# A change to a kernel

A Trainium2 kernel in Tile for eight cores. Each change is traced through the code before it is run; then its result is given, and at the end why.

## The inputs

From the reference program:

~~~python
kernel_name = 'mk_seq_preln_d1_jaxref_r4_6d8ef3'
~~~

The reference program's inputs, by name, type and shape, before any split over the cores:

~~~text
L0_attn_x: bfloat16 [8, 512, 512]
L0_attn_Wq: bfloat16 [512, 512]
L0_attn_Wk: bfloat16 [128, 512]
L0_attn_Wv: bfloat16 [128, 512]
L0_attn_memory: bfloat16 [128, 128]
L0_attn_memory_norm: bfloat16 [128, 1]
L0_attn_memory_weight: bfloat16 [1]
L0_ffn_router_w: bfloat16 [16, 512]
L0_ffn_e_bias: bfloat16 [16]
L0_ffn_gate_up_proj: bfloat16 [16, 384, 512]
L0_ffn_down_proj: bfloat16 [16, 512, 192]
L0_ffn_shared_gate_w: bfloat16 [192, 512]
L0_ffn_shared_up_w: bfloat16 [192, 512]
L0_ffn_shared_down_w: bfloat16 [512, 192]
~~~

## The kernel

This version passes the check below.

~~~python
from concourse import bass, mybir
from concourse.masks import make_identity
BF = mybir.dt.bfloat16
F32 = mybir.dt.float32
U32 = mybir.dt.uint32
I32 = mybir.dt.int32
ALU = mybir.AluOpType
ACT = mybir.ActivationFunctionType
AX = mybir.AxisListType
ET = mybir.EngineType
PSUM = bass.MemoryType.PSUM
NST = 4
EPS = 1e-5
class Plan:
    def __init__(self, caps):
        self.tasks = []
        self.free = {r: [0.0] * n for r, n in caps.items()}
    def add(self, eng, dur, fn, deps=(), prio=0.0, acq=(), rel=(), lag=None):
        t = dict(eng=eng, dur=dur, fn=fn, deps=[d for d in deps if d is not None], prio=prio, acq=acq, rel=rel,
                 lag=lag, end=None, n=len(self.tasks))
        self.tasks.append(t)
        return t
    def order(self, lat=0.25):
        todo, clock, done = list(self.tasks), {}, []
        while todo:
            best = {}
            for t in todo:
                if any(d["end"] is None for d in t["deps"]) or any(len(self.free[r]) < t["acq"].count(r) for r in t["acq"]):
                    continue
                at = clock.get(t["eng"], 0.0)
                for d in t["deps"]:
                    gap = d["lag"] if d["lag"] is not None else (0.07 if d["eng"] == t["eng"] else lat)
                    at = max(at, d["end"] + gap)
                for r in t["acq"]:
                    at = max(at, sorted(self.free[r])[t["acq"].count(r) - 1])
                best.setdefault(t["eng"], []).append((at, t))
            e = min(best, key=lambda k: min(a for a, _ in best[k]))
            first = min(a for a, _ in best[e])
            at, t = min(((a, t) for a, t in best[e] if a <= first + 0.03), key=lambda v: (v[1]["prio"], v[1]["n"]))
            for r in t["acq"]:
                self.free[r].remove(min(self.free[r]))
            t["end"] = at + t["dur"]
            t["at"] = at
            clock[t["eng"]] = t["end"]
            for r in t["rel"]:
                self.free[r].append(t["end"] + lat)
            todo.remove(t)
            done.append(t)
        return done
def input_shard_spec():
    ax = ("core_a", "core_b", "hbm")
    return {
        "L0_attn_x": (ax, None, None),
        "L0_ffn_gate_up_proj": (ax, None, None),
        "L0_ffn_down_proj": (ax, None, None),
    }
def kernel(tc, ins, outs):
    nc = tc.nc
    out = outs[0]
    x = ins["L0_attn_x"]
    with (
        tc.tile_pool(name="const", bufs=1) as cp,
        tc.tile_pool(name="work", bufs=2) as wp,
        tc.tile_pool(name="psum", bufs=1, space=PSUM) as pp,
        tc.tile_pool(name="dram", bufs=1, space=bass.MemoryType.DRAM) as dp,
    ):
        _body(tc, nc, ins, out, x, cp, wp, pp, dp)
def _body(tc, nc, ins, out, x, cp, wp, pp, dp):
    V, S, G, T = nc.vector, nc.scalar, nc.gpsimd, nc.tensor
    Eg = [cp.tile([128, 8, 1024], BF, name=f"Eg{j}") for j in range(3)]
    Ed = [cp.tile([128, 8, 512], BF, name=f"Ed{j}") for j in range(3)]
    outg = [dp.tile([8, 128, 512], BF, name=f"outg{s}") for s in range(NST - 1)]
    outl = [cp.tile([128, 8, 256], BF, name=f"outl{s}") for s in range(2)]
    with (
        tc.collective(
            replica_groups=[list(range(8))],
            shared_outs=[t[:] for t in Eg + Ed] + [t[:, :, :] for t in outg] + [t[:] for t in outl],
            sems=7 + NST,
        ) as cc,
        tc.manual_schedule(engines={ET.PE, ET.Activation, ET.DVE, ET.Pool}),
    ):
        sp_cm = tc.tile_pool(name="stage", bufs=1)
        sp = sp_cm.__enter__()
        pools = {}
        xin = cp.tile([128, NST, 512], BF, name="xin")
        for h in range(2):
            nc.sync.dma_start(out=xin[:, 2 * h:2 * h + 2, :],
                              in_=x[0, h * 256:(h + 1) * 256, :].rearrange("(s p) f -> p s f", p=128))
        wkv = sp.tile([128, 2, 512], BF, name="wkv")
        nc.scalar.dma_start(out=wkv[:, 0, :], in_=ins["L0_attn_Wk"][:, :])
        nc.scalar.dma_start(out=wkv[:, 1, :], in_=ins["L0_attn_Wv"][:, :])
        wq = sp.tile([128, 4, 512], BF, name="wq")
        nc.sync.dma_start(out=wq[:], in_=ins["L0_attn_Wq"].rearrange("(q p) h -> p q h", p=128))
        gup = ins["L0_ffn_gate_up_proj"]
        dwn = ins["L0_ffn_down_proj"]
        GU = sp.tile([128, 6, 512], BF, name="GU")
        Dn = sp.tile([128, 2, 4, 128], BF, name="Dn")
        Dt = sp.tile([128, 4, 128], BF, name="Dt")
        for e in range(2):
            ge = gup[e].rearrange("(a r) h -> r a h", a=2)
            nc.sync.dma_start(out=GU[:, 2 * e:2 * e + 2, :], in_=ge[0:128])
            de = dwn[e].rearrange("(b p) i -> p b i", p=128)
            nc.sync.dma_start(out=Dn[:, e], in_=de[:, :, 0:128])
            nc.sync.dma_start(out=Dt[:, :, 64 * e:64 * e + 64], in_=de[:, :, 128:192])
        for e in range(2):
            ge = gup[e].rearrange("(a r) h -> r a h", a=2)
            nc.sync.dma_start(out=GU[64 * e:64 * e + 64, 4:6, :], in_=ge[128:192])
        dum = cp.tile([128, 1], F32, name="dum")
        V.memset(dum[:], 0.0)
        S.activation(out=dum[:], in_=dum[:], func=ACT.Exp)
        ident = cp.tile([128, 128], BF, name="ident")
        make_identity(nc, ident[:])
        id32 = cp.tile([128, 128], F32, name="id32")
        G.tensor_copy(out=id32[:], in_=ident[:])
        mhalf = cp.tile([128, 4], F32, name="mhalf")
        G.memset(mhalf[:], -0.5)
        ones = cp.tile([128, 128], BF, name="ones")
        V.memset(ones[:], 1.0)
        on32 = cp.tile([128, 128], F32, name="on32")
        V.memset(on32[:], 1.0)
        wkT = cp.tile([128, 4, 128], BF, name="wkT")
        pid_ = cp.tile([128, 1], I32, name="pid_")
        G.iota(pid_[:], pattern=[[0, 1]], base=0, channel_multiplier=1)
        V.tensor_scalar(out=pid_[:], in0=pid_[:], scalar1=16, scalar2=None, op0=ALU.bitwise_and)
        msk = cp.tile([128, 2], F32, name="msk")
        V.tensor_copy(out=msk[:, 1:2], in_=pid_[:])
        V.tensor_scalar(out=msk[:, 0:1], in0=msk[:, 1:2], scalar1=-0.0625, scalar2=1.0, op0=ALU.mult, op1=ALU.add)
        V.tensor_scalar(out=msk[:, 1:2], in0=msk[:, 1:2], scalar1=0.0625, scalar2=None, op0=ALU.mult)
        vA = cp.tile([128, 4, 8, 17], BF, name="vA")
        G.memset(vA[:, :, :, 16:17], 1.0)
        mwb = cp.tile([128, 1], BF, name="mwb")
        nc.sync.dma_start(out=mwb[:], in_=ins["L0_attn_memory_weight"][:].partition_broadcast(128))
        memM = cp.tile([128, 128], BF, name="memM")
        nc.sync.dma_start(out=memM[:], in_=ins["L0_attn_memory"][:, :])
        nrm = cp.tile([128, 1], BF, name="nrm")
        nc.sync.dma_start(out=nrm[:], in_=ins["L0_attn_memory_norm"][:, :])
        SG = sp.tile([128, 4, 512], BF, name="SG")
        G.memset(SG[64:128, 2:4, :], 0.0)
        SD = sp.tile([128, 4, 256], BF, name="SD")
        G.memset(SD[:, :, 192:256], 0.0)
        for a, nm in ((0, "L0_ffn_shared_gate_w"), (1, "L0_ffn_shared_up_w")):
            nc.sync.dma_start(out=SG[:, a, :], in_=ins[nm][0:128, :])
            nc.sync.dma_start(out=SG[0:64, 2 + a, :], in_=ins[nm][128:192, :])
        nc.sync.dma_start(out=SD[:, :, 0:192], in_=ins["L0_ffn_shared_down_w"].rearrange("(b p) i -> p b i", p=128))
        rw = sp.tile([128, 512], BF, name="rw")
        G.memset(rw[:], 0.0)
        nc.sync.dma_start(out=rw[0:16, :], in_=ins["L0_ffn_router_w"][:, :])
        ebb = cp.tile([128, 16], BF, name="ebb")
        nc.sync.dma_start(out=ebb[:], in_=ins["L0_ffn_e_bias"][:].partition_broadcast(128))
        iota = cp.tile([128, 4, 16], F32, name="iota")
        G.iota(iota[:], pattern=[[0, 4], [1, 16]], base=0, channel_multiplier=0, allow_small_or_imprecise_dtypes=True)
        TAGS = ["gu", "y", "gu", "S", "pv", "S"]
        tpi = [0]
        def tp_psum(tags):
            tpi[0] += 1
            tag = tags[tpi[0] % len(tags)]
            return pp.tile([128, 4, 128], BF, name="tp", tag=tag, bufs=1 if tag in ("y", "pv") else 2)
        def tp4(dst, srcs, eng, tags=TAGS):
            ps = tp_psum(tags)
            for i, s_ in enumerate(srcs):
                T.transpose(ps[:, i, :], s_, ident[:])
            if dst is None:
                return ps
            if eng is V:
                V.tensor_copy(out=dst, in_=ps[:])
            else:
                S.copy(out=dst, in_=ps[:])
        def blk(t, n=4):
            return [t[:, 128 * k:128 * (k + 1)] for k in range(n)]
        ksum = cp.tile([128, 2], F32, name="ksum")
        jnk = wp.tile([128, 2, 512], BF, name="P", bufs=6)
        def centre(a):
            S.activation(out=jnk[:, a, :], in_=wkv[:, a, :], func=ACT.Copy, scale=-1.0 / 512,
                         accum_out=ksum[:, a:a + 1])
            S.activation(out=wkv[:, a, :], in_=wkv[:, a, :], func=ACT.Identity, bias=ksum[:, a:a + 1])
        centre(0)
        xT = cp.tile([128, 4, 512], BF, name="xT")
        mv = cp.tile([128, NST, 2], F32, name="mv")
        ve = cp.tile([128, NST], F32, name="ve")
        rs = cp.tile([128, NST], F32, name="rs")
        def stat(st):
            bs = wp.tile([128, 6], F32, name="bs")
            V.bn_stats(out=bs[:], in_=xin[:, st, :])
            V.bn_aggr(out=mv[:, st, :], in_=bs[:])
        def rstd(h):
            V.tensor_scalar(out=ve[:, 2 * h:2 * h + 2], in0=mv[:, 2 * h:2 * h + 2, 1], scalar1=EPS, scalar2=None,
                            op0=ALU.add)
            G.tensor_tensor(out=rs[:, 2 * h:2 * h + 2], in0=ve[:, 2 * h:2 * h + 2], in1=mhalf[:, 0:2], op=ALU.pow)
        def xtp(st, eng):
            tp4(xT[:, :, st * 128:(st + 1) * 128], blk(xin[:, st, :]), eng)
        for st in range(NST):
            xtp(st, S)
        stat(0)
        stat(1)
        rstd(0)
        stat(2)
        psk = tp4(wkT[:], blk(wkv[:, 0, :]), V)
        stat(3)
        rstd(1)
        wqT = cp.tile([128, 4, 4, 128], BF, name="wqT")
        tp4(wqT[:, 0], blk(wq[:, 0, :]), V)
        Rd = wp.tile([128, 2, 128], F32, name="Rd", bufs=1)
        V.tensor_scalar(out=Rd[:, 0, :], in0=id32[:], scalar1=mv[:, 0, 0:1], scalar2=None, op0=ALU.mult)
        V.tensor_scalar(out=Rd[:, 1, :], in0=id32[:], scalar1=rs[:, 0:1], scalar2=None, op0=ALU.mult)
        Rh = wp.tile([128, NST, 128], BF, name="Rh", bufs=1)
        for st in range(NST):
            S.activation(out=Rh[:, st, :], in_=ident[:], func=ACT.Copy, scale=rs[:, st:st + 1])
        mscr = dp.tile([2, NST, 128], F32, name="mscr")
        mrs = cp.tile([128, 2, 512], F32, name="mrs")
        nc.sync.dma_start(out=mscr[0].rearrange("s p -> p s"), in_=mv[:, :, 0])
        nc.sync.dma_start(out=mscr[1].rearrange("s p -> p s"), in_=rs[:])
        for a in range(2):
            nc.sync.dma_start(out=mrs[:, a, 128:512],
                              in_=mscr[a, 1:4].rearrange("s p -> (s p)").partition_broadcast(128))
        kps = pp.tile([128, 512], F32, name="prj", tag="S", bufs=2)
        for k in range(4):
            T.matmul(kps[:], lhsT=wkT[:, k, :], rhs=xT[:, k, :], start=(k == 0), stop=(k == 3))
        rsb = wp.tile([128, 512], F32, name="rsb", bufs=1)
        centre(1)
        rps = pp.tile([128, 512], F32, name="rsp", tag="y")
        T.matmul(rps[:], lhsT=ones[:], rhs=Rh[:].rearrange("p s t -> p (s t)"), start=True, stop=True)
        S.copy(out=rsb[:], in_=rps[:])
        mps = pp.tile([128, 2, 128], F32, name="qb", tag="S", bufs=2)
        T.matmul(mps[:], lhsT=on32[:], rhs=Rd[:], start=True, stop=True)
        S.copy(out=mrs[:, :, 0:128], in_=mps[:])
        nws = cp.tile([128, 4], F32, name="nws")
        wps = pp.tile([128, 4], F32, name="wsq", tag="y")
        kT = cp.tile([128, 2, 512], BF, name="kT")
        def nws_mm(q):
            for k in range(4):
                T.matmul(wps[:, q:q + 1], lhsT=wqT[:, q, k, :], rhs=ones[:, 0:1], start=(k == 0), stop=(k == 3))
        def nws_ev(qs):
            S.activation(out=nws[:, qs], in_=wps[:, qs], func=ACT.Copy, scale=-1.0)
        def k_ev(e):
            V.scalar_tensor_tensor(out=kT[:, e, :], in0=kps[:], scalar=msk[:, e:e + 1], in1=rsb[:], op0=ALU.mult,
                                   op1=ALU.mult)
        state = {}
        def q_mm(st, qs=(0, 1, 2, 3)):
            ss = slice(st * 128, (st + 1) * 128)
            if ("qp", st) not in state:
                state[("qp", st)] = pp.tile([128, 4, 128], F32, name="q", tag="gu", bufs=2)
            ps = state[("qp", st)]
            for q in qs:
                for k in range(4):
                    T.matmul(ps[:, q, :], lhsT=wqT[:, q, k, :], rhs=xT[:, k, ss], start=(k == 0), stop=(k == 3))
        def q_c(st, qs):
            ps = state[("qp", st)]
            ss = slice(st * 128, (st + 1) * 128)
            if qs[0] == 0:
                state[("qc", st)] = wp.tile([128, 4, 128], F32, name="qc", bufs=1)
                state[("qT", st)] = wp.tile([128, 4, 128], BF, name="qT")
            qc = state[("qc", st)]
            for q in qs:
                V.scalar_tensor_tensor(out=qc[:, q, :], in0=mrs[:, 0, ss], scalar=nws[:, q:q + 1], in1=ps[:, q, :],
                                       op0=ALU.mult, op1=ALU.add)
            n = len(qs)
            V.tensor_tensor(out=state[("qT", st)][:, qs[0]:qs[0] + n, :], in0=qc[:, qs[0]:qs[0] + n, :],
                            in1=mrs[:, 1:2, ss].to_broadcast([128, n, 128]), op=ALU.mult)
        def q_32(st):
            qc = state.pop(("qc", st))
            q32 = wp.tile([128, 4, 128], F32, name="q32", bufs=1)
            G.tensor_tensor(out=q32[:], in0=qc[:], in1=mrs[:, 1:2, st * 128:(st + 1) * 128].to_broadcast([128, 4, 128]),
                            op=ALU.mult)
            state[("q32", st)] = q32
        def sig_min(st):
            mn = wp.tile([128, 4, 128], F32, name="mn", bufs=1)
            V.tensor_scalar(out=mn[:], in0=state[("q32", st)][:], scalar1=0.0, scalar2=None, op0=ALU.min)
            state[("mn", st)] = mn
        def sig_act(st):
            mn = state[("mn", st)]
            e0 = wp.tile([128, 4, 128], F32, name="e0", bufs=1)
            S.activation(out=e0[:], in_=mn[:], func=ACT.Exp)
            S.activation(out=mn[:], in_=mn[:], func=ACT.Tanh, scale=0.5)
            state[("e0", st)] = e0
        def sig_u(st):
            mn = state[("mn", st)]
            V.scalar_tensor_tensor(out=mn[:], in0=state[("e0", st)][:], scalar=1.0, in1=mn[:], op0=ALU.add,
                                   op1=ALU.mult)
        def sig_s(st):
            e0 = state[("e0", st)]
            G.tensor_tensor(out=e0[:], in0=state[("mn", st)][:], in1=e0[:], op=ALU.subtract)
        def sig_fin(st):
            mn = state.pop(("mn", st))
            e0 = state.pop(("e0", st))
            q32 = state.pop(("q32", st))
            V.scalar_tensor_tensor(out=mn[:], in0=e0[:], scalar=3.0, in1=mn[:], op0=ALU.add, op1=ALU.mult)
            V.scalar_tensor_tensor(out=q32[:], in0=mn[:], scalar=0.5, in1=q32[:], op0=ALU.mult, op1=ALU.max)
            sgh = wp.tile([128, 4, 128], BF, name="sgh", bufs=1)
            V.tensor_copy(out=sgh[:], in_=q32[:])
            state[("sg", st)] = (sgh, q32)
        def sig_lo(st):
            sgh, sg = state[("sg", st)]
            sgl = wp.tile([128, 4, 128], BF, name="sgl", bufs=1)
            G.tensor_tensor(out=sgl[:], in0=sg[:], in1=sgh[:], op=ALU.subtract)
            state[("sgl", st)] = sgl
        def xa_den(st):
            sgh, sg = state[("sg", st)]
            dn = pp.tile([128, 4], F32, name="dn", tag="gu", bufs=2)
            for q in range(4):
                T.matmul(dn[:, q:q + 1], lhsT=sg[:, q, :], rhs=nrm32[:], start=True, stop=True)
            state[("dn", st)] = dn
        def xa_rd(st):
            rd = wp.tile([128, 4], F32, name="rd")
            V.reciprocal(out=rd[:], in_=state.pop(("dn", st))[:])
            V.tensor_scalar(out=rd[:], in0=rd[:], scalar1=wv[:, 0:1], scalar2=None, op0=ALU.mult)
            state[("rd", st)] = rd
        def xa_num(st):
            sgh, sg = state.pop(("sg", st))
            sgl = state.pop(("sgl", st))
            ps = pp.tile([128, 4, 128], F32, name="nm", tag="gu", bufs=2)
            for q in range(4):
                T.matmul(ps[:, q, :], lhsT=sgh[:, q, :], rhs=memM[:], start=True, stop=False)
                T.matmul(ps[:, q, :], lhsT=sgl[:, q, :], rhs=memM[:], start=False, stop=True)
            state[("nm", st)] = ps
        def xa_fin(st):
            ps = state.pop(("nm", st))
            rd = state.pop(("rd", st))
            xa = wp.tile([128, 512], F32, name="xa")
            for q in range(4):
                V.scalar_tensor_tensor(out=xa[:, 128 * q:128 * (q + 1)], in0=ps[:, q, :],
                                       scalar=rd[:, q:q + 1], in1=xin[:, st, 128 * q:128 * (q + 1)],
                                       op0=ALU.mult, op1=ALU.add)
            state[("xa", st)] = xa
        def qk(st, i, halves=(0, 1)):
            q, e = i // 2, i % 2
            qT = state[("qT", st)]
            sp = {h: pp.tile([128, 2, 512], F32, name="S", tag="S", bufs=2) for h in halves}
            for tt in range(4):
                for m in range(4):
                    if m // 2 not in sp:
                        continue
                    rows = slice(32 * m, 32 * m + 32)
                    T.matmul(sp[m // 2][:, m % 2, tt * 128:(tt + 1) * 128], lhsT=kT[rows, e, tt * 128:(tt + 1) * 128],
                             rhs=qT[rows, q, :], start=True, stop=True, tile_position=(32 * m, 0))
            state.setdefault(("S", st, i), {}).update(sp)
            state.setdefault(("P", st, i), [])
        def ex(st, i, half):
            P = wp.tile([128, 2, 512], BF, name="P", bufs=6)
            S.activation(out=P[:], in_=state[("S", st, i)][half][:], func=ACT.Exp, scale=0.25)
            state[("P", st, i)].append(P)
        def pv(st, i):
            q, e = i // 2, i % 2
            Ps = state.pop(("P", st, i))
            if e == 0:
                state["pv"] = pp.tile([128, 8, 17], F32, name="pv", tag="pv")
            pvt = state["pv"]
            for m in range(4):
                h = 2 * m + e
                for tt in range(4):
                    T.matmul(pvt[:, h, :], lhsT=Ps[m // 2][:, m % 2, tt * 128:(tt + 1) * 128], rhs=vA[:, tt, h, :],
                             start=(tt == 0), stop=(tt == 3))
            if e == 1:
                state[("pvt", st, q)] = pvt
        def pv_ev(st, q):
            pvt = state.pop(("pvt", st, q))
            if q == 0:
                state[("x2", st)] = wp.tile([128, 512], F32, name="x2", bufs=3)
            rc = wp.tile([128, 8, 1], F32, name="rc")
            V.reciprocal(out=rc[:], in_=pvt[:, :, 16:17])
            fs = slice(128 * q, 128 * (q + 1))
            V.tensor_tensor(out=state[("x2", st)][:, fs].rearrange("p (h d) -> p h d", h=8), in0=pvt[:, :, 0:16],
                            in1=rc[:].to_broadcast([128, 8, 16]), op=ALU.mult)
        def x2_add(st):
            x2 = state[("x2", st)]
            V.tensor_tensor(out=x2[:], in0=x2[:], in1=state.pop(("xa", st))[:], op=ALU.add)
            bs = wp.tile([128, 6], F32, name="bs")
            V.bn_stats(out=bs[:], in_=x2[:])
            m2 = wp.tile([128, 2], F32, name="m2")
            V.bn_aggr(out=m2[:], in_=bs[:])
            v2 = wp.tile([128, 1], F32, name="v2")
            V.tensor_scalar(out=v2[:], in0=m2[:, 1:2], scalar1=EPS, scalar2=None, op0=ALU.add)
            state[("ln2", st)] = (m2, v2)
        def ln_pow(st):
            m2, v2 = state[("ln2", st)]
            r2 = wp.tile([128, 1], F32, name="r2")
            G.tensor_tensor(out=r2[:], in0=v2[:], in1=mhalf[:, 0:1], op=ALU.pow)
            state[("r2", st)] = r2
        def ln_n(st):
            x2 = state[("x2", st)]
            m2, _ = state.pop(("ln2", st))
            r2 = state.pop(("r2", st))
            nh = wp.tile([128, 512], BF, name="nh", bufs=1)
            V.tensor_scalar(out=nh[:], in0=x2[:], scalar1=m2[:, 0:1], scalar2=r2[:, 0:1], op0=ALU.subtract,
                            op1=ALU.mult)
            n32 = wp.tile([128, 512], F32, name="n32", bufs=1)
            V.tensor_scalar(out=n32[:], in0=x2[:], scalar1=m2[:, 0:1], scalar2=r2[:, 0:1], op0=ALU.subtract,
                            op1=ALU.mult)
            nl = wp.tile([128, 512], BF, name="nl", bufs=1)
            V.tensor_tensor(out=nl[:], in0=n32[:], in1=nh[:], op=ALU.subtract)
            state[("n", st)] = (nh, nl)
        def x2_tp(st):
            nh, nl = state.pop(("n", st))
            ps = pp.tile([128, 8, 128], BF, name="x2tp", tag="gu", bufs=2)
            for i, src in enumerate((nh, nl)):
                for k in range(4):
                    T.transpose(ps[:, 4 * i + k, :], src[:, 128 * k:128 * (k + 1)], ident[:])
            state[("tp", st)] = ps
        def x2_ev(st):
            x2T = pools["w2"].tile([128, 8, 128], BF, name="x2T")
            V.tensor_copy(out=x2T[:], in_=state.pop(("tp", st))[:])
            state[("x2T", st)] = x2T
        def lg_mm(st):
            x2T = state[("x2T", st)]
            lg = pp.tile([128, 16], F32, name="lg", tag="gu", bufs=2)
            for i in range(8):
                T.matmul(lg[:], lhsT=x2T[:, i, :], rhs=rT[:, i % 4, 0:16], start=(i == 0), stop=(i == 7))
            state[("lg", st)] = lg
        def lg_tanh(st):
            th = wp.tile([128, 16], F32, name="th")
            S.activation(out=th[:], in_=state.pop(("lg", st))[:], func=ACT.Tanh, scale=0.5)
            state[("th", st)] = th
        def topk(st):
            th = state.pop(("th", st))
            sc = wp.tile([128, 16], F32, name="sc")
            V.tensor_scalar(out=sc[:], in0=th[:], scalar1=0.5, scalar2=0.5, op0=ALU.mult, op1=ALU.add)
            sel = wp.tile([128, 16], F32, name="sel")
            V.tensor_tensor(out=sel[:], in0=sc[:], in1=eb32[:], op=ALU.add)
            mx = wp.tile([128, 8], F32, name="mx")
            ix = wp.tile([128, 8], U32, name="ix")
            V.max_with_indices(out_max=mx[:], out_indices=ix[:], in_=sel[:])
            ixf = wp.tile([128, 4, 1], F32, name="ixf")
            V.tensor_copy(out=ixf[:, :, 0], in_=ix[:, 0:4])
            eq = wp.tile([128, 4, 16], F32, name="eq", bufs=1)
            V.tensor_tensor(out=eq[:], in0=iota[:], in1=ixf[:].to_broadcast([128, 4, 16]), op=ALU.is_equal)
            mk = wp.tile([128, 16], F32, name="mk")
            V.tensor_reduce(out=mk[:], in_=eq[:].rearrange("p a b -> p b a"), axis=AX.X, op=ALU.add)
            cm = wp.tile([128, 16], F32, name="cm")
            sm = wp.tile([128, 1], F32, name="sm")
            V.scalar_tensor_tensor(out=cm[:], in0=mk[:], scalar=1.0, in1=sc[:], op0=ALU.mult, op1=ALU.mult,
                                   accum_out=sm[:])
            V.tensor_scalar(out=sm[:], in0=sm[:], scalar1=1e-20, scalar2=None, op0=ALU.add)
            rr = wp.tile([128, 1], F32, name="rr")
            V.reciprocal(out=rr[:], in_=sm[:])
            cw = cws[st % 2]
            V.tensor_scalar(out=cw[:, 0:16].rearrange("p (j r) -> p r j", j=2),
                            in0=cm[:].rearrange("p (r j) -> p r j", j=2), scalar1=rr[:, 0:1], scalar2=0.5,
                            op0=ALU.mult, op1=ALU.mult)
        def c_tp(st):
            cps = pp.tile([128, 128], BF, name="ctp", tag="gu", bufs=2)
            T.transpose(cps[:], cws[st % 2][:], ident[:])
            state[("ctp", st)] = cps
        def c_ev(st):
            cs = wp.tile([16, 128], BF, name="cs")
            V.tensor_copy(out=cs[:], in_=state.pop(("ctp", st))[0:16, :])
            scr = dp.tile([16, 128], BF, name=f"scr{st}")
            nc.sync.dma_start(out=scr[:, :], in_=cs[:])
            cb = pools["w2"].tile([128, 24, 128], BF, name="cb")
            for j in range(2):
                nc.sync.dma_start(out=cb[:, 8 * j:8 * j + 8, :], in_=scr[8 * j:8 * j + 8, :].partition_broadcast(128))
            nc.sync.dma_start(out=cb[0:64, 16:24, :], in_=scr[0:8, :].partition_broadcast(64))
            nc.sync.dma_start(out=cb[64:128, 16:24, :], in_=scr[8:16, :].partition_broadcast(64))
            state[("cb", st)] = cb
        NBU = 8
        shw = [cp.tile([128, 3, 4, 128], BF, name=f"shw{j}") for j in range(2)]
        pairs = []
        for j in range(2):
            f = shw[j][:].rearrange("p a b c -> p (a b c)")
            pairs.append((f[:, 0:1024], f[:, 1024:1536], None))
        for j in range(3):
            for R in range(8):
                pairs.append((Eg[j][:, R, :], Ed[j][:, R, :], j * 8 + R))
        NB = len(pairs) // 2
        def moe_gu(st, b):
            x2T = state[("x2T", st)]
            gu = pp.tile([128, 2, 2, 128], F32, name="gu", tag="gu", bufs=2)
            for a in range(2):
                for i in range(2):
                    w = pairs[2 * b + i][0]
                    for k in range(4):
                        T.matmul(gu[:, i, a, :], lhsT=w[:, a * 512 + k * 128:a * 512 + (k + 1) * 128],
                                 rhs=x2T[:, k, :], start=(k == 0), stop=(k == 3))
            state[("gu", st, b)] = gu
        def moe_t(st, b):
            tt_ = pools["w2"].tile([128, 2, 128], BF, name="tt", bufs=3)
            S.activation(out=tt_[:], in_=state[("gu", st, b)][:, :, 0, :], func=ACT.Tanh, scale=0.5)
            state[("t", st, b)] = tt_
        def moe_A(st, b):
            gu = state.pop(("gu", st, b))
            A = pools["w2"].tile([128, 2, 128], BF, name="A", bufs=2)
            V.scalar_tensor_tensor(out=A[:], in0=state.pop(("t", st, b))[:], scalar=1.0, in1=gu[:, :, 0, :],
                                   op0=ALU.add, op1=ALU.mult)
            B = pools["w2"].tile([128, 2, 128], BF, name="B", bufs=NBU)
            V.tensor_tensor(out=B[:], in0=A[:], in1=gu[:, :, 1, :], op=ALU.mult)
            state[("B", st, b)] = B
        def moe_h(st, b):
            B = state.pop(("B", st, b))
            h = pools["w2"].tile([128, 2, 128], BF, name="h", bufs=14)
            ci = pairs[2 * b][2]
            if ci is None:
                V.tensor_scalar(out=h[:], in0=B[:], scalar1=0.5, scalar2=None, op0=ALU.mult)
            else:
                V.tensor_tensor(out=h[:], in0=B[:], in1=state[("cb", st)][:, ci:ci + 2, :], op=ALU.mult)
            state[("h", st, b)] = h
        def moe_dn(st, b, cs=slice(0, 512), last=True):
            if b == 0:
                state[("y", st, cs.start)] = pp.tile([128, 512], F32, name="y", tag="pv" if cs.start else "y")
            y = state[("y", st, cs.start)]
            h = state.pop(("h", st, b)) if last else state[("h", st, b)]
            for i in range(2):
                T.matmul(y[:, cs], lhsT=h[:, i, :], rhs=pairs[2 * b + i][1][:, cs], start=(b == 0 and i == 0),
                         stop=(b == NB - 1 and i == 1))
        def moe_out(st, cs=slice(0, 512)):
            o = pools["w2"].tile([128, 512], BF, name="o", bufs=1)
            V.tensor_tensor(out=o[:, cs], in0=state.pop(("y", st, cs.start))[:, cs], in1=state[("x2", st)][:, cs],
                            op=ALU.add)
            state[("o", st)] = o
        def moe_send(st, cs=slice(0, 512)):
            o = state.pop(("o", st))
            rows = slice(st * 128, (st + 1) * 128)
            if st < NST - 1:
                og = outg[st][:, :, :]
                inc = cc.remote_dma_broadcast_einops(og, o[:], remote_sem=cc.sems[6 + st], repeat="R p f -> S R p f")
                cc.wait_inc(cc.sems[6 + st], inc, acquire=[og])
                for r in range(0, 8, 2):
                    nc.sync.dma_start(out=out[r:r + 2, rows, :], in_=outg[st][r:r + 2, :, :])
            else:
                hf = cs.start // 256
                sem = cc.sems[6 + st + hf]
                inc = cc.remote_dma_broadcast_einops(outl[hf][:], o[:, cs], remote_sem=sem, repeat="R p f -> S p R f")
                cc.wait_inc(sem, inc, acquire=[outl[hf][:]])
                nc.sync.dma_start(out=out[:, rows, cs].rearrange("r p f -> p r f"), in_=outl[hf][:])
        nws_mm(0)
        nws_ev(slice(0, 1))
        q_mm(0, (0,))
        k_ev(0)
        q_c(0, [0])
        for q in range(1, 4):
            tp4(wqT[:, q], blk(wq[:, q, :]), (S, V, S)[q - 1], ["gu", "pv"])
        k_ev(1)
        qk(0, 0)
        for q in range(1, 4):
            nws_mm(q)
        q_mm(0, (1, 2, 3))
        nws_ev(slice(1, 4))
        ex(0, 0, 0)
        ex(0, 0, 1)
        q_c(0, [1, 2, 3])
        wvT = cp.tile([128, 4, 128], BF, name="wvT")
        wt = cp.tile([128, 1], F32, name="wt")
        wv = cp.tile([128, 1], F32, name="wv")
        w1m = cp.tile([128, 1], F32, name="w1m")
        vsc = cp.tile([128, NST], F32, name="vsc")
        nrm32 = cp.tile([128, 1], F32, name="nrm32")
        eb32 = cp.tile([128, 16], F32, name="eb32")
        cws = [cp.tile([128, 128], BF, name=f"cw{i}") for i in range(2)]
        rT = cp.tile([128, 4, 128], BF, name="rT")
        mines = [cp.tile([128, 3, 4, 128], BF, name=f"mine{j}") for j in range(3)]
        def w_tanh():
            S.activation(out=wt[:], in_=mwb[:], func=ACT.Tanh, scale=0.5)
        def w_prep():
            V.tensor_scalar(out=wv[:], in0=wt[:], scalar1=0.5, scalar2=0.5, op0=ALU.mult, op1=ALU.add)
            V.tensor_scalar(out=w1m[:], in0=wt[:], scalar1=-0.5, scalar2=0.5, op0=ALU.mult, op1=ALU.add)
            V.tensor_scalar(out=vsc[:], in0=rs[:], scalar1=w1m[:, 0:1], scalar2=None, op0=ALU.mult)
            V.tensor_copy(out=nrm32[:], in_=nrm[:])
            V.tensor_copy(out=eb32[:], in_=ebb[:])
        def v_mm(tts):
            if "psv" not in state:
                state["psv"] = pp.tile([128, 4, 128], F32, name="prjv", tag="y")
            psv = state["psv"]
            for tt in tts:
                for k in range(4):
                    T.matmul(psv[:, tt, :], lhsT=xT[:, k, tt * 128:(tt + 1) * 128], rhs=wvT[:, k, :],
                             start=(k == 0), stop=(k == 3))
        def v_ev():
            psv = state.pop("psv")
            for tt in range(4):
                V.tensor_scalar(out=vA[:, tt, :, 0:16], in0=psv[:, tt, :].rearrange("p (h d) -> p h d", h=8),
                                scalar1=vsc[:, tt:tt + 1], scalar2=None, op0=ALU.mult)
        MO = 120
        HALF = 12
        PVO = 20
        P = Plan({"S": 2, "gu": 2, "y": 1, "pv": 1, "P": 3, "h": 14, "x2": 3, "cb": 2, "xT": 2, "xa": 2, "qT": 2,
                  "q32": 1, "sg": 1, "n": 1, "o": 1, "Bu": NBU})
        A_ = P.add
        def tptask(dst, srcs, tag, prio, deps=(), d=0.3):
            box = []
            def pe():
                ps = pp.tile([128, 4, 128], BF, name="tp", tag=tag, bufs=1 if tag in ("y", "pv") else 2)
                for i, s_ in enumerate(srcs):
                    T.transpose(ps[:, i, :], s_, ident[:])
                box.append(ps)
            a = A_("PE", d, pe, deps, prio, acq=(tag,))
            a["stage"] = True
            return A_("DVE", 0.34, lambda: V.tensor_copy(out=dst, in_=box[0][:]), [a], prio, rel=(tag,))
        A_("ACT", 1.8, None, (), -100)
        wv1 = A_("ACT", 0.1, w_tanh, (), -80)
        wv2 = A_("DVE", 0.4, w_prep, [wv1], -80)
        tv = tptask(wvT[:], blk(wkv[:, 1, :]), "gu", -50)
        v1 = A_("PE", 0.55, lambda: v_mm((0, 1)), [tv], -50, acq=("y",))
        v1 = A_("PE", 0.55, lambda: v_mm((2, 3)), [v1], -50)
        v2 = A_("DVE", 1.05, v_ev, [v1, wv2], -50, rel=("y",))
        A_("Pool", 0.3, lambda: [G.memset(t[:], 0.0) for t in cws], (), 5)
        wsend, dma_prev = {}, None
        for j in range(3):
            m_ = mines[j]
            tg = [tptask(m_[:, a], blk(GU[:, 2 * j + a, :]), "gu", 30 + 10 * j) for a in range(2)]
            srcs = [Dn[:, j, b, :] for b in range(4)] if j < 2 else [Dt[:, b, :] for b in range(4)]
            td = tptask(m_[:, 2], srcs, "gu", 31 + 10 * j)
            def send(j=j, d=0):
                m2_ = mines[j][:].rearrange("p a b c -> p (a b c)")
                dst, src = ((Eg[j], m2_[:, 0:1024]), (Ed[j], m2_[:, 1024:1536]))[d]
                inc = cc.remote_dma_broadcast_einops(dst[:], src, remote_sem=cc.sems[2 * j + d],
                                                     repeat="R p f -> S p R f")
                cc.wait_inc(cc.sems[2 * j + d], inc, acquire=[dst[:]])
            sg_ = A_("Pool", 0.1, send, tg, 30 + 10 * j)
            sd_ = A_("Pool", 0.1, lambda j=j: send(j, 1), [td, sg_], 31 + 10 * j)
            g_ = A_("DMA", 6.0, None, [sg_], 30 + 10 * j, lag=2.0)
            d_ = A_("DMA", 3.0, None, [sd_], 31 + 10 * j, lag=2.0)
            wsend[j] = (g_, d_)
        shd = {}
        for j in range(2):
            for a in range(3):
                srcs = blk(SG[:, 2 * j + a, :]) if a < 2 else [SD[:, b, 128 * j:128 * (j + 1)] for b in range(4)]
                shd[j, a] = tptask(shw[j][:, a], srcs, "gu", 45 + j)
        trT = tptask(rT[:], blk(rw[:]), "gu", 44)
        qT, xaD = [None] * NST, [None] * NST
        mrD = A_("DMA", 0.1, None, (), -100, lag=8.0)
        for st in range(NST):
            pr = -60 + 100 * st if st else 45
            if st:
                a = A_("PE", 0.55, lambda st=st: q_mm(st, (0, 1)), [], pr, acq=("gu", "qT"))
                a = A_("PE", 0.55, lambda st=st: q_mm(st, (2, 3)), [a], -30)
                qT[st] = A_("DVE", 1.65, lambda st=st: q_c(st, [0, 1, 2, 3]), [a, mrD], -1, acq=("q32",),
                            rel=("gu",))
            a = A_("Pool", 1.15, lambda st=st: q_32(st), [qT[st]], pr, acq=("sg",))
            a = A_("DVE", 0.34, lambda st=st: sig_min(st), [a], pr)
            a = A_("ACT", 1.05, lambda st=st: sig_act(st), [a], pr - 1)
            a = A_("DVE", 0.61, lambda st=st: sig_u(st), [a], pr)
            a = A_("Pool", 1.25, lambda st=st: sig_s(st), [a], pr)
            a = A_("DVE", 1.85, lambda st=st: sig_fin(st), [a], pr, rel=("q32",) if st else ())
            dn = A_("PE", 0.25, lambda st=st: xa_den(st), [a], pr, acq=("gu",))
            r_ = A_("DVE", 0.2, lambda st=st: xa_rd(st), [dn, wv2], pr, rel=("gu",))
            lo = A_("Pool", 1.15, lambda st=st: sig_lo(st), [a], pr)
            nm = A_("PE", 0.53, lambda st=st: xa_num(st), [lo, dn], pr, acq=("gu",))
            xaD[st] = A_("DVE", 1.05, lambda st=st: xa_fin(st), [nm, r_], pr, acq=("xa",), rel=("gu", "sg"))
        prev_pv = pqk = pg = ph = None
        for st in range(NST):
            evs = []
            for i in range(8):
                n = 8 * st + i
                pr = 10 + 12.5 * n
                if 0 < n < HALF:
                    a = A_("PE", 0.5, lambda st=st, i=i: qk(st, i, (0,)), [qT[st], pqk], pr, acq=("S",))
                    e0 = A_("ACT", 0.91, lambda st=st, i=i: ex(st, i, 0), [a], pr, acq=("P",), rel=("S",))
                    a = A_("PE", 0.5, lambda st=st, i=i: qk(st, i, (1,)), [a], pr, acq=("S",))
                    e1 = A_("ACT", 0.91, lambda st=st, i=i: ex(st, i, 1), [a, e0], pr, rel=("S",))
                    pqk = a
                elif n:
                    a = A_("PE", 0.6, lambda st=st, i=i: qk(st, i), [qT[st], pqk], pr, acq=("S", "S"))
                    e0 = A_("ACT", 0.91, lambda st=st, i=i: ex(st, i, 0), [a], pr, acq=("P",), rel=("S",))
                    e1 = A_("ACT", 0.91, lambda st=st, i=i: ex(st, i, 1), [a, e0], pr, rel=("S",))
                    pqk = a
                else:
                    e1 = A_("ACT", 0.0, None, [], -99, acq=("P", ))
                p_ = A_("PE", 0.42, lambda st=st, i=i: pv(st, i), [e1, v2, prev_pv], pr + PVO,
                        acq=("pv",) if i % 2 == 0 else (), rel=("P",))
                prev_pv = p_
                if i % 2:
                    evs.append(A_("DVE", 0.33, lambda st=st, q=i // 2: pv_ev(st, q), [p_], -10, rel=("pv",),
                                  acq=("x2",) if i == 1 else ()))
            P0 = -5
            a = A_("DVE", 1.4, lambda st=st: x2_add(st), evs + [xaD[st]], P0, rel=("xa", "qT") if st else ("xa",))
            a = A_("Pool", 0.5, lambda st=st: ln_pow(st), [a], P0)
            a = A_("DVE", 1.3, lambda st=st: ln_n(st), [a], P0, acq=("n",))
            a = A_("PE", 0.55, lambda st=st: x2_tp(st), [a], P0, acq=("gu",))
            x2t = A_("DVE", 0.6, lambda st=st: x2_ev(st), [a], P0, acq=("xT",), rel=("gu", "n"))
            a = A_("PE", 0.25, lambda st=st: lg_mm(st), [x2t, trT], P0, acq=("gu",))
            a = A_("ACT", 0.07, lambda st=st: lg_tanh(st), [a], P0, rel=("gu",))
            a = A_("DVE", 1.2, lambda st=st: topk(st), [a], P0)
            a = A_("PE", 0.1, lambda st=st: c_tp(st), [a], P0, acq=("gu",))
            a = A_("DVE", 0.13, lambda st=st: c_ev(st), [a], P0, acq=("cb",), rel=("gu",))
            a = A_("DMA", 0.03, None, [a], P0, lag=2.2)
            cbD = A_("DMA", 2.4, None, [a], P0, lag=2.2)
            pd = None
            for b in range(NB):
                pr = 60 + MO + 100 * st + 100 * b / NB
                wg, wd = [], []
                for i in range(2):
                    pi = 2 * b + i
                    if pi < 2:
                        wg += [shd[pi, 0], shd[pi, 1]]
                        wd += [shd[pi, 2]]
                    else:
                        j = (pi - 2) // 8
                        wg.append(wsend[j][0])
                        wd.append(wsend[j][1])
                g = A_("PE", 1.06, lambda st=st, b=b: moe_gu(st, b), [x2t, pg] + wg, pr, acq=("gu", "Bu"))
                t = A_("ACT", 0.27, lambda st=st, b=b: moe_t(st, b), [g], -2)
                B = A_("DVE", 0.74, lambda st=st, b=b: moe_A(st, b), [t], 0, rel=("gu",))
                fin = st == NST - 1
                h = A_("DVE", 0.2, lambda st=st, b=b: moe_h(st, b), [B, ph] + ([cbD] if b else []), -0.5, acq=("h",),
                       rel=("Bu",))
                pg, ph = g, h
                cs = slice(0, 256) if fin else slice(0, 512)
                pd = A_("PE", 0.27 if fin else 0.53, lambda st=st, b=b, cs=cs, fin=fin: moe_dn(st, b, cs, not fin),
                        [h, pd] + wd, pr - 20, acq=("y",) if b == 0 else (),
                        rel=(() if fin else ("h",)) + (("cb", "xT") if b == NB - 1 else ()))
            o = A_("DVE", 0.33 if fin else 0.6, lambda st=st, cs=cs: moe_out(st, cs), [pd], -20, acq=("o",),
                   rel=("y",) + (() if fin else ("x2",)))
            A_("Pool", 0.1, lambda st=st, cs=cs: moe_send(st, cs), [o], -20, rel=("o",))
        cs = slice(256, 512)
        for b in range(NB):
            pd = A_("PE", 0.27, lambda b=b: moe_dn(NST - 1, b, cs, True), [pd], 2000, acq=("pv",) if b == 0 else ())
        o = A_("DVE", 0.33, lambda: moe_out(NST - 1, cs), [pd], -20, acq=("o",))
        A_("Pool", 0.1, lambda: moe_send(NST - 1, cs), [o], -20)
        seq = P.order()
        print("PLAN", max(t["end"] for t in seq), {e: round(sum(t["dur"] for t in seq if t["eng"] == e), 1) for e in ("PE", "ACT", "DVE", "Pool", "DMA")})
        last = max(i for i, t in enumerate(seq) if t.get("stage"))
        for i, t in enumerate(seq):
            if t["fn"] is not None:
                t["fn"]()
            if i == last:
                sp_cm.__exit__(None, None, None)
                w2_cm = tc.tile_pool(name="work2", bufs=2)
                pools["w2"] = w2_cm.__enter__()
        w2_cm.__exit__(None, None, None)
~~~

## The check

Each version is built for the chip and then run in the instruction-level simulator with its race detector on. The run must end, and the outputs must be finite and agree with the reference within bounds. A version can fail by a data race, a semaphore race, a deadlock, NaN or inf, wrong values, a read of memory that it has not written, or a refusal by the build. The simulator fills memory that was never written with NaN and refuses most reads of bytes that still belong to an earlier tile. Tile gives a tile its slot at its first write; tiles of one tag take their slots in the order in which the code first writes them, while other ready work may be reordered; a deadlock over slots is found when the kernel is built.

## Change 1, to the kernel above

~~~diff
--- before.py
+++ after.py
@@ -70,12 +70,13 @@
     Eg = [cp.tile([128, 8, 1024], BF, name=f"Eg{j}") for j in range(3)]
     Ed = [cp.tile([128, 8, 512], BF, name=f"Ed{j}") for j in range(3)]
     outg = [dp.tile([8, 128, 512], BF, name=f"outg{s}") for s in range(NST - 1)]
+    okA = cp.tile([128, 8, 4], F32, name="okA")
     outl = [cp.tile([128, 8, 256], BF, name=f"outl{s}") for s in range(2)]
     with (
         tc.collective(
             replica_groups=[list(range(8))],
-            shared_outs=[t[:] for t in Eg + Ed] + [t[:, :, :] for t in outg] + [t[:] for t in outl],
-            sems=7 + NST,
+            shared_outs=[t[:] for t in Eg + Ed] + [t[:, :, :] for t in outg] + [t[:] for t in outl] + [okA[:]],
+            sems=8 + NST,
         ) as cc,
         tc.manual_schedule(engines={ET.PE, ET.Activation, ET.DVE, ET.Pool}),
     ):
@@ -126,6 +127,10 @@
         V.tensor_copy(out=msk[:, 1:2], in_=pid_[:])
         V.tensor_scalar(out=msk[:, 0:1], in0=msk[:, 1:2], scalar1=-0.0625, scalar2=1.0, op0=ALU.mult, op1=ALU.add)
         V.tensor_scalar(out=msk[:, 1:2], in0=msk[:, 1:2], scalar1=0.0625, scalar2=None, op0=ALU.mult)
+        rcs = cp.tile([128, NST, 32], F32, name="rcs")
+        okM = cp.tile([128, 4], F32, name="okM")
+        okf = cp.tile([128, 1], F32, name="okf")
+        oki = cp.tile([128, 1], I32, name="oki")
         vA = cp.tile([128, 4, 8, 17], BF, name="vA")
         G.memset(vA[:, :, :, 16:17], 1.0)
         mwb = cp.tile([128, 1], BF, name="mwb")
@@ -355,11 +360,73 @@
             pvt = state.pop(("pvt", st, q))
             if q == 0:
                 state[("x2", st)] = wp.tile([128, 512], F32, name="x2", bufs=3)
-            rc = wp.tile([128, 8, 1], F32, name="rc")
-            V.reciprocal(out=rc[:], in_=pvt[:, :, 16:17])
+            rc = rcs[:, st, 8 * q:8 * q + 8].rearrange("p (h o) -> p h o", o=1)
+            V.reciprocal(out=rc, in_=pvt[:, :, 16:17])
             fs = slice(128 * q, 128 * (q + 1))
             V.tensor_tensor(out=state[("x2", st)][:, fs].rearrange("p (h d) -> p h d", h=8), in0=pvt[:, :, 0:16],
-                            in1=rc[:].to_broadcast([128, 8, 16]), op=ALU.mult)
+                            in1=rc.to_broadcast([128, 8, 16]), op=ALU.mult)
+        def ok_dve():
+            f = rcs[:].rearrange("p s c -> p (s c)")
+            ge = wp.tile([128, 128], F32, name="okge", bufs=1)
+            V.tensor_scalar(out=ge[:], in0=f, scalar1=1e-30, scalar2=None, op0=ALU.is_ge)
+            cnt = wp.tile([128, 1], F32, name="okc", bufs=1)
+            V.scalar_tensor_tensor(out=ge[:], in0=f, scalar=1e25, in1=ge[:], op0=ALU.is_le, op1=ALU.mult,
+                                   accum_out=cnt[:])
+            state["cnt"] = cnt
+        def ok_mm():
+            ps = pp.tile([128, 1], F32, name="okp", tag="gu", bufs=2)
+            T.matmul(ps[:], lhsT=on32[:], rhs=state["cnt"][:], start=True, stop=True)
+            state["okp"] = ps
+        def ok_ev():
+            V.tensor_copy(out=okM[:], in_=state.pop("okp")[:].to_broadcast([128, 4]))
+        def ok_send():
+            sem = cc.sems[7 + NST]
+            inc = cc.remote_dma_broadcast_einops(okA[:], okM[:], remote_sem=sem, repeat="R p f -> S p R f")
+            cc.wait_inc(sem, inc, acquire=[okA[:]])
+        def ok_fin():
+            V.tensor_reduce(out=okf[:], in_=okA[:].rearrange("p r f -> p (r f)"), axis=AX.X, op=ALU.min)
+            V.tensor_copy(out=oki[:], in_=okf[:])
+        def safe_attn(st):
+            for q in range(4):
+                pvt = pp.tile([128, 8, 17], F32, name="pv", tag="pv")
+                for h in range(8):
+                    m, e = h // 2, h % 2
+                    rows = slice(32 * m, 32 * m + 32)
+                    sp_ = pp.tile([128, 2, 512], F32, name="S", tag="S", bufs=2)
+                    T.matmul(sp_[:, 0, :], lhsT=state[("qT", st)][rows, q, :], rhs=kT[rows, e, :], start=True,
+                             stop=True, tile_position=(32 * m, 0))
+                    mx = wp.tile([128, 1], F32, name="smx")
+                    V.tensor_reduce(out=mx[:], in_=sp_[:, 0, :], axis=AX.X, op=ALU.max)
+                    V.tensor_scalar(out=mx[:], in0=mx[:], scalar1=-0.25, scalar2=None, op0=ALU.mult)
+                    Pr = wp.tile([128, 2, 512], BF, name="P", bufs=6)
+                    S.activation(out=Pr[:, 0, :], in_=sp_[:, 0, :], func=ACT.Exp, scale=0.25, bias=mx[:])
+                    ps = pp.tile([128, 4, 128], BF, name="tp", tag="gu", bufs=2)
+                    for tt in range(4):
+                        T.transpose(ps[:, tt, :], Pr[:, 0, tt * 128:(tt + 1) * 128], ident[:])
+                    V.tensor_copy(out=Pr[:, 1, :].rearrange("p (a b) -> p a b", a=4), in_=ps[:])
+                    for tt in range(4):
+                        T.matmul(pvt[:, h, :], lhsT=Pr[:, 1, tt * 128:(tt + 1) * 128], rhs=vA[:, tt, h, :],
+                                 start=(tt == 0), stop=(tt == 3))
+                state[("pvt", st, q)] = pvt
+                pv_ev(st, q)
+        def safe_all():
+            for st in range(NST):
+                q_mm(st)
+                q_c(st, [0, 1, 2, 3])
+                for f in (q_32, sig_min, sig_act, sig_u, sig_s, sig_fin, xa_den, xa_rd, sig_lo, xa_num, xa_fin,
+                          safe_attn, x2_add, ln_pow, ln_n, x2_tp, x2_ev, lg_mm, lg_tanh, topk, c_tp, c_ev):
+                    f(st)
+                fin = st == NST - 1
+                for cs in ((slice(0, 256), slice(256, 512)) if fin else (slice(0, 512),)):
+                    for b in range(NB):
+                        if cs.start == 0:
+                            moe_gu(st, b)
+                            moe_t(st, b)
+                            moe_A(st, b)
+                            moe_h(st, b)
+                        moe_dn(st, b, cs, cs.stop == 512)
+                    moe_out(st, cs)
+                    moe_send(st, cs)
         def x2_add(st):
             x2 = state[("x2", st)]
             V.tensor_tensor(out=x2[:], in0=x2[:], in1=state.pop(("xa", st))[:], op=ALU.add)
@@ -698,13 +765,17 @@
             o = A_("DVE", 0.33 if fin else 0.6, lambda st=st, cs=cs: moe_out(st, cs), [pd], -20, acq=("o",),
                    rel=("y",) + (() if fin else ("x2",)))
             A_("Pool", 0.1, lambda st=st, cs=cs: moe_send(st, cs), [o], -20, rel=("o",))
+        a = A_("DVE", 0.5, ok_dve, evs, 100)
+        a = A_("PE", 0.1, ok_mm, [a], 100, acq=("gu",))
+        a = A_("DVE", 0.1, ok_ev, [a], 100, rel=("gu",))
+        a = A_("Pool", 0.1, ok_send, [a], 100, lag=4.0)
+        A_("DVE", 0.2, ok_fin, [a], 100)
         cs = slice(256, 512)
         for b in range(NB):
             pd = A_("PE", 0.27, lambda b=b: moe_dn(NST - 1, b, cs, True), [pd], 2000, acq=("pv",) if b == 0 else ())
         o = A_("DVE", 0.33, lambda: moe_out(NST - 1, cs), [pd], -20, acq=("o",))
         A_("Pool", 0.1, lambda: moe_send(NST - 1, cs), [o], -20)
         seq = P.order()
-        print("PLAN", max(t["end"] for t in seq), {e: round(sum(t["dur"] for t in seq if t["eng"] == e), 1) for e in ("PE", "ACT", "DVE", "Pool", "DMA")})
         last = max(i for i, t in enumerate(seq) if t.get("stage"))
         for i, t in enumerate(seq):
             if t["fn"] is not None:
@@ -713,4 +784,7 @@
                 sp_cm.__exit__(None, None, None)
                 w2_cm = tc.tile_pool(name="work2", bufs=2)
                 pools["w2"] = w2_cm.__enter__()
+        okv = nc.values_load(oki[0:1, 0:1], min_val=0, max_val=16384)
+        with tc.If(okv < 16384):
+            safe_all()
         w2_cm.__exit__(None, None, None)
~~~

### Trace

1. Hunks in order.
 - `okA` [128,8,4] F32 is added, joins `shared_outs`, and `sems` goes from 7+NST=11 to 8+NST=12.
 - `rcs` [128,4,32], `okM` [128,4], `okf` and `oki` [128,1] are added in the const pool.
 - `pv_ev` writes its reciprocals into a slice of `rcs` instead of the rotating tile `rc`.
 - New functions are `ok_dve`, `ok_mm` (tag "gu"), `ok_ev`, `ok_send` (`cc.sems[11]`), `ok_fin`, `safe_attn` (tags "pv", "S", "P", "gu") and `safe_all`, which calls the existing stage functions again.
 - The plan gains five tasks, and the `print` goes.
 - At the end, `values_load` reads `oki`, and `with tc.If(okv < 16384): safe_all()` follows.

2. Semaphore indices. Weights use `2*j+d`, so 0..5. `outg` uses 6+st, so 6, 7, 8. `outl` uses 6+3+hf, so 9 and 10. `cc.sems[7 + NST]` is index 11, the last of 12. No main-path send shares it.

3. `rcs` writes. For st=0, q=0 the slice is columns 0..7 of row 0; for st=1, q=2 it is 16..23 of row 1; for st=3, q=3 it is 24..31 of row 3. All 4·32=128 columns per partition are written before `ok_dve`. That task depends on `evs`, which after the loop is only the list of st=3, but `pv` tasks are chained by `prev_pv` and each "pv" slot needs the previous `pv_ev`, so all earlier evacuations precede it in the emitted order. Tile tracks the read after write on `rcs`.

4. The count. `is_ge` gives 1 or 0; the second instruction multiplies by `is_le` and sums 128 columns into `cnt`. The matmul with `on32` sums over 128 partitions, so the healthy total is 128·128 = 16384, exact in fp32. `okM` receives it from PSUM through VectorE, a legal reader. The broadcast fills `okA` [128,8,4] from [128,4], shape S p R f, and the minimum over 32 values is 16384 if every core is healthy. `oki` converts to I32. Every core gets the same minimum, so the branch is taken by all cores or by none. With ordinary data the block is skipped at run time.

5. Is a skipped block harmless to the build? `safe_all` is traced in Python whatever `okv` turns out to be, so its instructions and tile accesses are part of the program and enter dependency tracking and slot allocation. Each call must therefore obtain fresh tiles or touch tiles whose lifetime can extend to the end.

6. First call of `safe_all`: `q_mm(0)`. The body reads `if ("qp", st) not in state: state[("qp", st)] = pp.tile([128, 4, 128], F32, name="q", tag="gu", bufs=2)`, then `ps = state[("qp", st)]`, then matmuls into `ps`. Was the key removed by the main path? `q_c` does `ps = state[("qp", st)]`, a plain lookup. A look through the remaining functions finds pops for "qc", "q32", "mn", "e0", "sg", "sgl", "dn", "rd", "nm", "xa", "pvt", "ln2", "r2", "n", "tp", "lg", "th", "ctp", "gu", "t", "B", "h", "y", "o" and "psv"; none names "qp". So the key survives for st=0, 1, 2, 3.

7. Consequence: inside the If, `q_mm(0)` does not request a new PSUM tile. It writes the very tile first written by the opening `q_mm(0, (0,))`, and `q_c(0, ...)` reads it. The same holds for the tiles of st=1..3, first written by plan tasks. Tile makes one release per tile, depending on all of its accessors, so the release of each of those four "gu" tiles now depends on instructions inside the final If.

8. Slots by hand. Tag "gu" has `bufs=2`.
 - The q tile of st=0 takes one slot at `q_mm(0, (0,))` and keeps it until the If.
 - One slot remains: transposes for `wqT`, `wvT`, the weights and others pass through it one after another.
 - The st=1 tile, written by the plan's `q_mm(st, (0, 1))`, takes the second slot, also held until the If.
 - The next tile of the tag (a later `moe_gu`, `lg_mm`, `x2_tp` and so on, and surely the q tile of st=2) needs a slot at its first write. Neither holder can release before the If.
 - The If comes after all planned work in PE order, and its guard needs `oki`, which needs `ok_mm`, whose `okp` itself has tag "gu".

9. Could anything break that cycle? The planner's `rel=("gu",)` on `q_c` only steers the Python order; it frees no Tile slot. Having the block not taken at run time does not remove its accessors at build time. Four q tiles cannot live together in two slots while later tiles of the tag must be written between them. The cycle stands: a PE write of a third concurrent "gu" tile waits on a release that follows later PE instructions of the same engine.

10. Could a single free slot have caused trouble even earlier? Between the st=0 and st=1 tiles each "gu" tile is evacuated before the next is needed, except where the plan holds two at once; with such an overlap the block merely arrives sooner. Either way it is the same failure.

11. Remaining places in `safe_all`. `qc` and `qT` are made afresh because `qs[0] == 0`. `safe_attn` makes its own `pvt`, `sp_` and `Pr`; "pv" has one slot, freed by `pv_ev`. "h" for st=3 holds NB=13 tiles of 14. `moe_dn` makes a new y at b=0, with tag "y" and then "pv". `x2`, `cb` and `x2T` are made afresh. The stage pool is closed, but `wqT`, `xT`, `kT` and `vA` lie in the const pool.

12. `remote_dma_broadcast_einops` and `wait_inc` inside an If reuse sems 6..10. How their counts are formed under a branch is not printed; it is not needed for the verdict.

13. New operands. `safe_attn` reads one PSUM tensor per VectorE instruction, its exp bias is a [128,1] SBUF operand, and the transposes write BF into a BF PSUM tile. `values_load` reads partition 0, column 0 of `oki`, written by `ok_fin`. SBUF growth is about a kilobyte per partition.

14. Weighing. The health check itself closes. The certain fault on every schedule is the stale `("qp", st)` entry: four PSUM tiles of a two-slot tag are kept alive to the end of the program, while every later tile of the tag waits on them. The forecast is a slot deadlock found when the kernel is built, before any simulated instruction. A smaller possibility is that the builder reports the reuse as a refusal instead.

Verdict before the run: it deadlocks (chance of passing: 5 in 100).

### Result

The version deadlocked.

~~~text
concourse.bass_interp.DeadlockException: Deadlock detected!
Tile tp_536 (needed by I-537, InstMatmult from kernel.py::647) is waiting for a slot of tag 'gu' of pool 'psum' (bufs=2); all of that tag's slots are held by q_295, q_524.
If the tiles on a line above must be live at the same time, raise bufs= for their tag or give some of them another tag.
Core 0, ins I-538, InstMatmult from kernel.py::647 deadlocked waiting for instruction I-537, InstMatmult from kernel.py::647 to start in instruction I-538
Core 0, ins I-539, InstMatmult from kernel.py::647 deadlocked waiting for instruction I-538, InstMatmult from kernel.py::647 to start in instruction I-539
Core 0, ins I-541, InstMatmult from kernel.py::250 deadlocked waiting for instruction I-540, InstMatmult from kernel.py::647 to start in instruction I-541
Core 0, ins I-542, InstMatmult from kernel.py::250 deadlocked waiting for instruction I-541, InstMatmult from kernel.py::250 to start in instruction I-542
Core 0, ins I-543, InstMatmult from kernel.py::250 deadlocked waiting for instruction I-542, InstMatmult from kernel.py::250 to start in instruction I-543
Core 0, ins I-544, InstMatmult from kernel.py::250 deadlocked waiting for instruction I-543, InstMatmult from kernels/tile_own_1
~~~

## Trying a fix

Steps 6 to 9 found it: q_295 and q_524, the two holders of tag 'gu', are q tiles kept alive by the stale ("qp", st) entries, and tp_536, likely a planned weight transpose, waits. The entry has to go at the last q_c of each tile.

~~~diff
--- before.py
+++ after.py
@@ -250,5 +250,5 @@
                     T.matmul(ps[:, q, :], lhsT=wqT[:, q, k, :], rhs=xT[:, k, ss], start=(k == 0), stop=(k == 3))
         def q_c(st, qs):
-            ps = state[("qp", st)]
+            ps = state.pop(("qp", st)) if qs[-1] == 3 else state[("qp", st)]
             ss = slice(st * 128, (st + 1) * 128)
             if qs[0] == 0:
~~~

q_c(0, [0]) keeps the entry for q_mm(0, (1, 2, 3)); every call that ends in 3 drops it, so safe_all makes four fresh tiles and the old ones release before the If. The other surviving entries, qT, x2, x2T and cb, are overwritten before safe_all reads them. The remaining risk is what the deadlock hid: repeated sends to outg and outl inside the arm, and the value load. Chance of passing: 70 in 100.

The patched version passed the check.

The run confirms that the pop at the last `q_c` of each tile cures the fault; the patched version was not run on a chip. It adds no order and gives up no part of the change. The forecast's "The other surviving entries, qT, x2, x2T and cb" is incomplete: ("S", st, i), "pv" and "cnt" also stay in `state`, but `safe_all` reads none of them. The fallback arm's values stay unproven, since healthy data skips it.

## Why change 1 failed

Tile releases a tile only after all its accessors, and the Python trace runs the `tc.If` body whatever `okv` is; the first half is Tile's release rule, the second is plain in the code. Before the change the "qp" keys also lingered, but nothing looked them up after that stage's last `q_c`, so each q tile was released there and its slot came free for later tiles of the tag.

On a chip. The build stops while the instructions are being ordered, so no program exists and nothing reaches a chip.

The trace in hindsight. The forecast was right. Step 6 decided it by finding that no pop names "qp", and steps 7 to 9, which hold in what the verdict needs, carried it to the two slots held until the If.

Step 6's list of pops leaves out "P" and "okp", and neither is "qp". Step 10 says too much: two planned tiles that share the one remaining slot need not block, since the second can wait for the first one's evacuation on another engine. The recounts agree: semaphore 11 is the last of 12, the healthy total is 128·128 = 16384, and 26 pairs give NB = 13.

Step 8 left open which tile would wait; the result shows a `tp` tile. Step 14 kept a refusal as a smaller possibility; the message settles it as a deadlock.

Step 12 left open how counts are formed under a branch. Arms may announce different totals, and the patched version passed with the same sends inside the If, so that doubt closes for the check.

To carry over. When a change calls stage functions a second time, including in a branch that is never taken, check every get-or-create entry in their shared state: a key left behind hands back an old tile and extends its slot to the second call.
